# A change to a kernel

A Trainium2 kernel in raw Bass. Each change is traced through the code before it is run; then its result is given, and at the end why.

## The inputs

The reference program's inputs, by name, type and shape:

~~~text
x: float32 [6250, 128]
src: int32 [100000]
dst: int32 [100000]
edge_attr_16: float32 [100000, 16]
L0_gnn_Wk: float32 [128, 128]
L0_gnn_bk: float32 [128]
L0_gnn_Wq: float32 [128, 128]
L0_gnn_bq: float32 [128]
L0_gnn_Wv: float32 [128, 128]
L0_gnn_bv: float32 [128]
L0_gnn_Wa: float32 [128, 128]
L0_gnn_ba: float32 [128]
L0_gnn_rel_att: float32 [8, 16, 16]
L0_gnn_rel_msg: float32 [8, 16, 16]
L0_gnn_rel_pri: float32 [8]
L0_gnn_skip: float32 [1]
L1_gnn_We: float32 [16, 128]
L1_gnn_be: float32 [128]
L1_gnn_W1: float32 [4, 128, 128]
L1_gnn_b1: float32 [4, 128]
L1_gnn_W2: float32 [4, 128, 128]
L1_gnn_b2: float32 [4, 128]
L1_gnn_gamma: float32 [4, 128]
L1_gnn_beta: float32 [4, 128]
L2_gnn_W1: float32 [128, 128]
L2_gnn_b1: float32 [128]
L2_gnn_W2: float32 [128, 128]
L2_gnn_b2: float32 [128]
L3_gnn_W: float32 [128, 128]
L3_gnn_W_self: float32 [128, 128]
~~~

## The kernel

This version passes the check below. Parts that the changes do not touch are left out, as marked.

~~~python
from contextlib import ExitStack
import itertools
import numpy as np
import concourse.bass as bass
from concourse import mybir
def build_program(nc, t, out):
    f32, i32 = mybir.dt.float32, mybir.dt.int32
    ALU, ACT, AX = mybir.AluOpType, mybir.ActivationFunctionType, mybir.AxisListType
    ds = bass.ds
    P = 128
    N, D = t["x"].shape
    E, ED = t["edge_attr_16"].shape
    LAYERS = t["L1_gnn_W1"].shape[0]
    HEADS, DK = t["L0_gnn_rel_att"].shape[:2]
    J = 4
    CHUNK = J * P
    CHUNKS = -(-E // CHUNK)
    EP = CHUNKS * CHUNK
# ... lines 19 to 22 left out
    STEPS = CHUNKS + WINDOWS - 1
    LAST = STEPS
    assert STEPS % 2 == 0 and CHUNKS % 4 == 0 and WINDOWS % 2 == 1
    RING = 7
    GROUP = 7
    assert CHUNKS % RING == 0 and WINDOWS % GROUP == 0
    FLAT = EP // P
    FH = J * HEADS
# ... lines 31 to 33 left out
    FLOOR = -1.5e38
# ... lines 35 to 41 left out
    HALVES = ((0, 4), (4, 7))
# ... lines 43 to 47 left out
    with ctx:
        def sb(name, shape, dt=f32):
            return ctx.enter_context(nc.sbuf_tensor(name, shape, dt))
        def pb(name, shape, dt=f32):
            return ctx.enter_context(nc.psum_tensor(name, shape, dt))
        def sem(name):
            return ctx.enter_context(nc.semaphore(name))
# ... lines 55 to 62 left out
        v_d = dram("value_rows_by_edge", (CHUNKS, P, J * D))
        score_d = dram("scores_by_edge", (EP * HEADS,))
        weight_d = dram("weights_by_edge", (EP * HEADS,))
        attr_sorted_d = dram("edge_attr_sorted", (EP, ED))
        gate_d = dram("gates_by_edge", (CHUNKS, P, J * D))
        x_res = sb("x_res", [P, WINDOWS, D])
        h_res = sb("h_res", [P, WINDOWS, D])
        kv_words = RING * J * 2 * D
        sums = sb("sums", [P, max(WINDOWS * AGGW, kv_words)])
        agg = sums[:, 0:WINDOWS * AGGW].rearrange("p (w k) -> p w k", k=AGGW)
        kv_rows = sums[:, 0:kv_words].rearrange("p (s j d) -> p s j d", s=RING, j=J)
        score = sb("score", [P, CHUNKS, FH])
        q_res = sb("q_res", [P, WINDOWS + 1, D])
        scan_a = q_res[:, :, :].rearrange("p w d -> p (w d)")[:, 0:FLAT * HEADS]
        scan_b = sums[:, 0:FLAT * HEADS]
        rows = sb("rows", [P, RING * J * COLS])
        ring = rows[:, 0:RING * CHUNK].rearrange("p (s j d) -> p s j d", s=RING, j=J)
        dst_rows = rows[:, 0:RING * CHUNK].rearrange("p (s e) -> p s e", s=RING)
        vals = rows[:, :].rearrange("p (s j k) -> p s j k", s=RING, j=J)
        gates = q_res[:, :, :].rearrange("p w d -> p (w d)")[:, 0:RING * J * D]\
            .rearrange("p (s j d) -> p s j d", s=RING, j=J)
        assert D == P
        onehots = sb("onehots", [P, 4, J, P])
        onehot, msg = onehots[:, 0:2], onehots[:, 2:4]
        onehot_t = onehot
        gate = sb("gate", [P, 2, J, D])
        group_y = gate[:, :, :, :].rearrange("p u j d -> p (u j) d")[:, 0:GROUP]
# ... lines 90 to 94 left out
        score_words = score[:, :, :].rearrange("p c k -> p (c k)")
# ... lines 96 to 101 left out
        dst_flat = nodes[:, 2 * GROUP_WORDS:2 * GROUP_WORDS + FLAT]
        prod = msg[:, 0, :, 0:D]
        part = sb("part", [P, FH])
        attr_t = sb("attr_t", [P, 2, P])
        idx = sb("idx", [P, RING, J], i32)
        ea_in = sb("ea_in", [P, 2, J * ED])
        dst_ch = sb("dst_ch", [P, CHUNKS * J])
        agg_words = sums[:, :]
        int_flat = agg_words[:, 0:FLAT].bitcast(i32)
        src_flat = agg_words[:, FLAT:3 * FLAT].bitcast(i32).rearrange("p (t i) -> p t i", t=2)
        cmp = agg_words[:, 3 * FLAT:3 * FLAT + CHUNKS]
# ... lines 113 to 118 stand in the diff
        sort_tri = msg[:, 0, 0, 0:P]
        sort_src, sort_idx, sort_dst = idx[:, 1, :], idx[:, 0, :], part[:, 0:1]
        sort_attr = ea_in[:, 0, 0:ED]
# ... lines 122 to 125 left out
        ident = sb("ident", [P, P])
        node_id = sb("node_id", [P, WINDOWS + 1])
        win_base = sb("win_base", [P, WINDOWS + 1])
        iota_chunk = sb("iota_chunk", [P, CHUNKS])
        last_f = sb("last_f", [1, CHUNKS])
        last_i = sb("last_i", [1, CHUNKS], i32)
        last_step = sb("last_step", [1, CHUNKS])
        free_at = sb("free_at", [1, CHUNKS], i32)
# ... lines 134 to 155 left out
        rden = sb("rden", [P, GROUP, HEADS])
        kv_out = gate[:, :, 0:2, :].rearrange("p u j d -> p u (j d)")
# ... lines 158 to 162 left out
        pri = sb("pri", [P, HEADS])
# ... lines 164 to 168 left out
        w2 = sb("w2", [P, D])
        b1_col = sb("b1_col", [P, 1])
        b2_row = sb("b2_row", [P, 3, D])
# ... lines 172 to 182 stand in the diff
        ps_mm = [pb("ps_mm0", [P, 512]), pb("ps_mm1", [P, 512])]
        dst_loaded = sem("dst_loaded")
        consts_made = sem("consts_made")
# ... lines 186 to 230 left out
        idx_loaded = [sem(f"idx_loaded{r}") for r in range(RING)]
        rows_landed = [sem(f"rows_landed{r}") for r in range(RING)]
        gates_landed = [sem(f"gates_landed{r}") for r in range(RING)]
        values_landed = [sem(f"values_landed{r}") for r in range(RING)]
        spilled = [sem(f"spilled{r}") for r in range(RING)]
        dst_row_landed = [sem(f"dst_row_landed{r}") for r in range(RING)]
# ... lines 237 to 245 left out
        ones_set = sem("ones_set")
        segsum_ready = sem("segsum_ready")
# ... lines 248 to 254 stand in the diff
        node_in_ready = sem("node_in_ready")
        node_turned = sem("node_turned")
# ... lines 257 to 264 left out
        scores_stored = sem("scores_stored")
        scores_flat = sem("scores_flat")
        nb_loaded = sem("nb_loaded")
        ends_ready = sem("ends_ready")
        ends_turned = sem("ends_turned")
        carry_row = sem("carry_row")
# ... lines 271 to 276 stand in the diff
        ea_copied = sem("ea_copied")
        waits_alone = {e: sem(f"waits_alone_{e}") for e in ("pe", "act", "dve", "pool", "sp")}
# ... lines 279 to 283 left out
        onehot_no = lambda k, s: k * N_ONEHOT + s + (1 if isinstance(k, int) and k <= 1 else 2)
        GROUPS = WINDOWS // GROUP
        def wait_alone(eng, name, semaphore, value):
            eng.wait_ge(semaphore, value).then_inc(waits_alone[name], 1)
        def one_before(value, count):
            return nc.s_assert_within(value - 1, 0, count - 2, skip_runtime_bounds_check_because="it is inside an If of value != 0")
# ... lines 290 to 300 left out
        class StepRow:
# ... lines 302 to 307 left out
            def ends(self, step):
                return (self.rows[self.at + step] >> END_[0]) != 0
        def each_step(eng, name, body, after=None, buffers=2, behind=None):
            def load_rows(first):
                regs = [eng.alloc_register(f"{name}_row{i}_{next(load_no)}") for i in range(ROWS)]
                eng.load(regs, steps[0:1, ds(first, ROWS)])
# ... lines 314 to 318 left out
            with engine_loop(eng, 0, LAST // UNROLL) as i:
                rows_, regs = load_rows(i * UNROLL)
                for n in range(UNROLL):
                    body(i * UNROLL + (n + 1), (n + 1) % buffers, i * (UNROLL // 2) + (n + 1) // 2, StepRow(rows_, n + 1 + BEFORE))
                    if behind is not None and n + 1 in behind:
                        turn_ = StepRow(rows_, UNROLL + BEFORE)
                        with eng.If(turn_.ends(-1 - UNROLL)):
                            behind[n + 1](turn_.get(GROUP_, GROUPS - 1, -1 - UNROLL))
                if after is not None:
# ... lines 328 to 383 left out
        def _(sp):
            sp.wait_ge(consts_made, 1)
            for tile_, name in ((int_flat[:, :], "dst"), (src_flat[:, 0, :], "src")):
                sp.dma_start(tile_[0:full, :], t[name][0:full * FLAT].rearrange("(p i) -> p i", p=full))\
                    .then_inc(dst_loaded, 16)
                sp.dma_start(tile_[full:full + 1, 0:rest], t[name][full * FLAT:E].rearrange("(p i) -> p i", p=1))\
                    .then_inc(dst_loaded, 16)
            whole = (N // P) * P
            sp.dma_start(x_res[:, 0:N // P, :], t["x"][0:whole, :].rearrange("(w p) d -> p w d", p=P))\
                .then_inc(x_loaded, 16)
            sp.wait_ge(cleared, 1)
            sp.dma_start(x_res[0:N - whole, N // P, :], t["x"][whole:N, :]).then_inc(x_loaded, 16)
# ... lines 396 to 405 left out
            sp.dma_start(edge_nb[1:P, 0:1], flat_rows[0:P - 1, FLAT - 1:FLAT]).then_inc(nb_loaded, 16)
            sp.dma_start(edge_nb[0:P - 1, 1:2], flat_rows[1:P, 0:1]).then_inc(nb_loaded, 16)
            with if_unsorted(sp, "sp"):
                sp.wait_ge(attr_padded, 32)
                with sp.Fori(0, FLAT) as i:
# ... lines 411 to 413 left out
                sp.wait_ge(sort_attr_loaded, 16 * FLAT)
                sp.wait_ge(edges_moved, 32 * FLAT)
                sp.wait_ge(sources_moved, 32 * FLAT)
# ... lines 417 to 419 left out
                sp.dma_start(edge_nb[1:P, 0:1], flat_rows[0:P - 1, FLAT - 1:FLAT]).then_inc(sort_reloaded, 16)
# ... lines 421 to 430 left out
            for dst, src in loads_once():
                sp.dma_start(dst, src).then_inc(params_loaded, 16)
            sp.dma_start(tab_d[1].rearrange("(p w) d -> p (w d)", p=P),
                         score[:, :, :].rearrange("p c k -> p (c k)")[:, 0:WINDOWS * D]).then_inc(table_cleared, 16)
            def store_kv(w, u, turn):
# ... lines 436 to 438 left out
            sp.wait_ge(kv_stored[0], 16 * ((WINDOWS + 1) // 2))
            sp.wait_ge(kv_stored[1], 16 * (WINDOWS // 2))
# ... lines 441 to 446 stand in the diff
                gathers = kind != "values"
                before = 0 if kind == "scores" else (k - 1) * (CHUNKS // slots)
                gates_before = (k - L1_PASS) * (CHUNKS // slots)
# ... lines 450 to 452 left out
                def give(c, r):
                    if gathers:
                        sp.sem_inc(slot_free, 1)
                    if kind == "scores":
                        sp.dma_start(dst_rows[:, r, :], dst_by_chunk[ds(c, 1), 0, :].broadcast_to([P, CHUNK]))\
                            .then_inc(dst_row_landed[r], 16)
                    if kind == "edges":
                        sp.dma_start(gates[:, r, :, :], gate_d[ds(c, 1)].rearrange("c p (j d) -> p (c j) d", d=D))\
                            .then_inc(gates_landed[r], 16)
                    if kind == "values":
# ... lines 463 to 467 left out
                if kind in ("edges", "rows"):
                    wait_alone(sp, "sp", group_stored, (k - 1) * (16 * GROUPS))
                    wait_alone(sp, "sp", segsum_ready, N_STEP * sum_no(k))
                wait_alone(sp, "sp", read_sem, read_base)
                for c in range(ahead):
                    give(c, c)
                if also is not None:
                    also()
                if kind == "scores":
                    sp.wait_ge(dst_row_landed[0], 16)
                    sp.sem_inc(dst_row_ready, 1)
                def body(c, r, turn):
                    left = CHUNKS - c if isinstance(c, int) and c >= CHUNKS - slots else CHUNKS
                    if gathers and left > slots - 1:
                        load_idx(c + slots - 1, (r + slots - 1) % slots)
                    if left > ahead:
                        if not (isinstance(c, int) and c < 2):
                            until = sp.value_load(free_at[0:1, ds(c - 2, 1)], min_val=0, max_val=LAST + 1)
                            wait_alone(sp, "sp", read_sem, until + read_base)
# ... lines 487 to 492 stand in the diff
                    if gathers:
                        wait_alone(sp, "sp", rows_landed[r], (before + turn + 1) * (16 * J))
                    else:
                        sp.wait_ge(values_landed[r], (turn + 1) * 16)
                    if kind == "edges":
                        sp.wait_ge(gates_landed[r], (gates_before + turn + 1) * 16)
                    sp.sem_inc(rows_ready, 1)
                    if kind == "scores":
# ... lines 501 to 503 left out
            sp.wait_ge(table_cleared, 16)
            chunk_pass(0, "scores", score_added, 0)
# ... lines 506 to 522 stand in the diff
                sp.dma_start(w2[:, :], one(t["L1_gnn_W2"]).rearrange("l a b -> (l a) b")).then_inc(layer_weights, 16)
                sp.dma_start(b1_col[:, :], one(t["L1_gnn_b1"]).rearrange("l a -> a l")).then_inc(layer_weights, 16)
                for n, name in enumerate(("L1_gnn_b2", "L1_gnn_gamma", "L1_gnn_beta")):
                    sp.dma_start(b2_row[:, n, :], one(t[name]).broadcast_to([P, D])).then_inc(layer_weights, 16)
            with sp.Fori(0, LAYERS) as l:
                k = l + L1_PASS
                chunk_pass(k, "edges", gates_added, l * N_ONEHOT, l & 1, also=lambda: layer_loads(l))
            sp.wait_ge(gates_added, LAYERS * N_ONEHOT)
            for n in range(3):
                k = CONV_PASS + n
                chunk_pass(k, "rows", segsum_ready, N_STEP * sum_no(k), (LAYERS + n) % 2)
            sp.wait_ge(out_stored, 16 * (GROUPS + 1))
        @block.gpsimd
        def _(pool):
# ... lines 537 to 547 left out
            nc.gpsimd.iota(iota_chunk[:, :], [[1, CHUNKS]], base=0, channel_multiplier=0,
# ... lines 549 to 557 left out
            nc.gpsimd.memset(score[:, :, :], 0.0)
            nc.gpsimd.memset(ident[:, :], 0.0).then_inc(consts_made, 1)
            pool.wait_ge(consts_made, 2)
            nc.gpsimd.affine_select(out=ident[:, :], in_=ident[:, :], compare_op=ALU.not_equal, fill=1.0,
                                    base=0, pattern=[[-1, P]], channel_multiplier=1).then_inc(consts_made, 1)
            with if_unsorted(pool, "pool"):
                pool.sem_inc(batches_moved, 1)
                with pool.Fori(0, FLAT) as i:
# ... lines 566 to 576 left out
                    pool.sem_inc(batches_moved, 1)
            def gather_pass(k, table):
                first = isinstance(k, int) and k == 0
                target = kv_rows if first else ring
                before = 0 if first else (k - 1) * (CHUNKS // RING)
                def body(c, r, turn):
                    pool.wait_ge(idx_loaded[r], (before + turn + 1) * 16)
                    wait_alone(pool, "pool", slot_free, before * RING + c + 1)
# ... lines 585 to 588 left out
                each_chunk(pool, RING, body)
            def keep_h(w, u, turn):
                pool.wait_ge(h0_ready, w + 1)
# ... lines 592 to 598 stand in the diff
                nc.gpsimd.tensor_copy(vals[:, r, :, D:D + HEADS],
                                      score[:, ds(c, 1), :].rearrange("p c (j h) -> p (c j) h", h=HEADS))
                nc.gpsimd.tensor_tensor(
                    out=vals[:, r, :, 0:D].rearrange("p j (h d) -> p j h d", d=DK),
                    in0=vals[:, r, :, 0:D].rearrange("p j (h d) -> p j h d", d=DK),
# ... lines 604 to 609 stand in the diff
            with pool.Fori(0, LAYERS) as l:
                gather_pass(l + L1_PASS, tables)
            for n in range(3):
                gather_pass(CONV_PASS + n, tables)
        @block.tensor
        def _(pe):
            pe.sem_inc(node_turned, 1)
            pe.wait_ge(consts_made, 3)
            pe.wait_ge(order_counted, 1)
            nc.tensor.matmul(ps_mm[1][:, 0:1], ones_row[:, :], sort_small[:, 0:1], start=True, stop=True)\
                .then_inc(order_summed, 1)
            with if_unsorted(pe, "pe"):
                pe.wait_ge(sort_tri_made, 1)
                with pe.Fori(0, NP) as i:
                    wait_alone(pe, "pe", sort_counted, i + 1)
                    nc.tensor.matmul(ps_mm[1][:, 0:1], sort_tri, sort_run[:, FLAT - 1:FLAT], start=True, stop=True)
                    nc.tensor.matmul(ps_mm[1][:, 1:2], ones_row[:, :], sort_run[:, FLAT - 1:FLAT], start=True, stop=True)\
                        .then_inc(sort_summed, 1)
            pe.wait_ge(lasts_made, 1)
            nc.tensor.matmul(ps_mm[0][:, 0:CHUNKS], ones_row[0:1, :], last_step[0:1, :],
                             start=True, stop=True).then_inc(lasts_spread, 1)
            pe.wait_ge(params_loaded, 16 * len(loads_once()))
            nc.tensor.transpose(ps_t[0][:, 0:P], w_in[:, 0, :], ident[:, :])
            nc.tensor.transpose(ps_t[0][:, P:2 * P], w_in[:, 1, :], ident[:, :]).then_inc(w_turned, 1)
            pe.wait_ge(w_copied, 1)
            for n in range(2):
                nc.tensor.matmul(ps_big[0][:, n * D:n * D + D], w_in_t[:, n, :], rel[:, n, :], start=True, stop=True)
                last = nc.tensor.matmul(ps_big[1][:, n * D:n * D + D], b_mat[:, n, :], rel[:, n, :], start=True, stop=True)
            last.then_inc(w_fused, 1)
            pe.wait_ge(w_ready, 1)
            def project(w, u):
                pe.wait_ge(h0t_ready, w + 1)
                if not (isinstance(w, int) and w < 2):
# ... lines 643 to 645 left out
            def turn_h0(w, u, turn):
                pe.wait_ge(h0_ready, w + 1)
                if not (isinstance(w, int) and w < 2):
                    pe.wait_ge(h0t_ready, w - 1)
                nc.tensor.transpose(ps_t[u][:, 0:P], node_u[:, u, :], ident[:, :]).then_inc(h0_turned, 1)
# ... lines 651 to 655 left out
            def spread_q(s, u, turn, row):
# ... lines 657 to 661 left out
                for j in range(J):
                    last = nc.tensor.matmul(ps_big[u][:, j * D:j * D + D], onehot_t[:, u, j, :],
                                            q_res[:, ds(row.get(WIN_, WINDOWS), 1), :].rearrange("p w d -> p (w d)"),
                                            start=True, stop=True)
                last.then_inc(q_spread, 1)
                if not is_first(s):
                    wait_alone(pe, "pe", ea_copied, s)
                    pe.wait_ge(gate_ready, s - 1)
                    nc.tensor.matmul(ps_mm[1 - u][:, :], attr_t[0:J * ED + 1, 1 - u, :],
                                     w_edge[0:J * ED + 1, :, :].rearrange("p j d -> p (j d)"),
                                     start=True, stop=True).then_inc(edge_projected, 1)
                wait_alone(pe, "pe", ea_loaded[u], (turn + 1) * 16)
# ... lines 674 to 685 stand in the diff
                for sem_, at in zip(ready, ready_at):
                    pe.wait_ge(sem_, at)
                if not is_first(s):
# ... lines 689 to 691 left out
                for j in range(J):
                    last = nc.tensor.matmul(ps_seg[u % 2][:, 0:width], onehots[:, u, j, :], rhs(j), start=j == 0, stop=j == J - 1)
                last.then_inc(segsum_ready, 1)
            def turn_group(n, g, halves):
                wait_alone(pe, "pe", node_in_ready, n * GROUPS + g + 1)
                wait_alone(pe, "pe", node_t_ready, (n * GROUPS + g) * 2 + (g * (len(halves) - 2) + 1))
                for (a, b), source, bank in halves:
                    for i in range(a, b):
                        last = nc.tensor.transpose(bank[:, (i - a) * P:(i - a + 1) * P], source[:, i, :], ident[:, :])
                    last.then_inc(node_turned, 1)
            def sum_products(n, g, halves, products, ready):
                wait_alone(pe, "pe", node_finished, n * GROUPS + g + 1)
                for h, (a, b) in enumerate(HALVES):
                    ready(h)
                    for i in range(a, b):
                        pairs = products(i)
                        for m, (left, right) in enumerate(pairs):
                            last = nc.tensor.matmul(ps_mm[h][:, (i - a) * D:(i - a + 1) * D], left, right,
                                                    start=m == 0, stop=m == len(pairs) - 1)
                    last.then_inc(node_mm2_ready, 1)
            of_window = lambda t_, i: t_[:, i * P:(i + 1) * P]
            halves_u = [(h, group_u, ps_t[n]) for n, h in enumerate(HALVES)]
            halves_self = [(h, self_u, ps_big[n]) for n, h in enumerate(HALVES)]
# ... lines 715 to 719 left out
            def attend(s, u, turn, row):
                slot = row.get(SLOT_, RING - 1)
                sum_segments(1, s, u, row, COLS, lambda j: vals[:, ds(slot, 1), j, :].rearrange("p s k -> p (s k)"),
                             (weighted,), (row.get(CHUNK_, CHUNKS - 1) + 1,))
# ... lines 724 to 727 left out
            with pe.Fori(0, LAYERS) as l:
# ... lines 729 to 732 left out
                def layer_hidden(g):
                    wait_alone(pe, "pe", layer_weights, (l + 1) * 96)
                    for h, (a, b) in enumerate(HALVES):
# ... lines 736 to 741 left out
                def add_gates(s, c, slot, u):
                    wait_alone(pe, "pe", rows_ready, c + k * CHUNKS + 1)
                    wait_alone(pe, "pe", msg_ready, s + l * N_STEP - (0 if is_first(s) else 1))
                    for n, source in enumerate((gates, ring)):
                        last = nc.tensor.matmul(ps_big[u][:, :], ident[:, :],
                                                source[:, ds(slot, 1), :, :].rearrange("p s j d -> p (s j d)"),
                                                start=n == 0, stop=n == 1)
                    last.then_inc(gates_added, 1)
                add_gates(0, 0, 0, 0)
                def edge_layer(s, u, turn, row):
                    add_gates(s + 1, row.get(CHUNK_, CHUNKS - 1, 1), row.get(SLOT_, RING - 1, 1), 1 - u)
# ... lines 753 to 756 left out
            for i_conv in range(3):
# ... lines 758 to 769 left out
                def convolve(s, u, turn, row):
                    slot = row.get(SLOT_, RING - 1)
                    sum_segments(k, s, u, row, D, lambda j: ring[:, ds(slot, 1), j, :].rearrange("p s d -> p (s d)"),
                                 (rows_ready,), (row.get(CHUNK_, CHUNKS - 1) + (k * CHUNKS + 1),))
# ... lines 774 to 777 left out
        def _(act):
            act.sem_inc(node_t_ready, 1)
# ... lines 780 to 782 left out
            def norm_relu(w, u, turn):
                if not (isinstance(w, int) and w < 2):
# ... lines 785 to 787 left out
                                     bias=nmr[:, ds(w, 1)], scale=rstd[:, ds(w, 1)]).then_inc(h0_ready, 1)
            each_window(act, norm_relu)
# ... lines 790 to 795 stand in the diff
                    .then_inc(ea_loaded[u], 16)
            def make_gates(s, u, turn, row):
                if is_first(s):
# ... lines 799 to 804 stand in the diff
                act.wait_ge(ea_turned, s + 1)
                nc.scalar.copy(attr_t[0:J * ED, u, :], ps_t[u][0:J * ED, 0:P]).then_inc(ea_copied, 1)
# ... lines 807 to 820 stand in the diff
                wait_alone(act, "act", group_done, n * GROUPS + g + 1)
                act.dma_start(tab_d[ds(table, 1), ds(g * (GROUP * P), GROUP * P), :].rearrange("t (w p) d -> p (t w) d", p=P),
                              h_res[:, ds(g * GROUP, GROUP), :]).then_inc(group_stored, 16)
                nc.scalar.copy(agg[:, ds(g * GROUP, GROUP), 0:D], zero_col[:, :].rearrange("p (a b) -> p a b", a=1)
                               .to_broadcast([P, GROUP, D])).then_inc(agg_cleared, 1)
            def store_out(g):
                act.wait_ge(group_done, sum_no(LIN_PASS) * GROUPS + g + 1)
                if isinstance(g, int) and g == GROUPS - 1:
                    w0, whole = g * GROUP, N // P
                    act.dma_start(out[w0 * P:whole * P, :].rearrange("(w p) d -> p w d", p=P),
                                  x_res[:, w0:whole, :]).then_inc(out_stored, 16)
                    act.dma_start(out[whole * P:N, :], x_res[0:N - whole * P, whole, :]).then_inc(out_stored, 16)
# ... lines 833 to 835 left out
            copies_u = [(group_t, ps_t[n], h) for n, h in enumerate(HALVES)]
            copies_self = [(self_t, ps_big[n], h) for n, h in enumerate(HALVES)]
            def copy_group(n, g, copies):
                for m, (to, bank, (a, b)) in enumerate(copies):
# ... lines 840 to 846 left out
            with act.Fori(0, LAYERS) as l:
                def hidden(g):
                    for h, (a, b) in enumerate(HALVES):
# ... lines 850 to 856 left out
                def relu(s, u, turn, row):
                    wait_alone(act, "act", segsum_ready, s + (l + 1) * N_STEP - (0 if is_first(s) else 1))
# ... lines 859 to 879 left out
        def _(dve):
            V = nc.vector
            dve.sem_inc(node_finished, 1)
# ... lines 883 to 902 left out
            dve.sem_inc(order_counted, 1)
            dve.wait_ge(order_summed, 1)
            V.tensor_copy(unsorted[:, :], ps_mm[1][0:1, 0:1]).then_inc(order_known, 1)
            with if_unsorted(dve, "dve"):
# ... lines 907 to 911 left out
                dve.sem_inc(sort_tri_made, 1)
                OPS_NODE, OPS_MOVE, began = 7, 4, own.n
                with dve.Fori(0, NP) as i:
# ... lines 915 to 918 left out
                    dve.sem_inc(sort_counted, 1)
# ... lines 920 to 926 left out
                with dve.Fori(0, FLAT) as i:
# ... lines 928 to 934 left out
                    dve.sem_inc(sort_ready, 1)
# ... lines 936 to 951 left out
            def divide(x, by, quotient, remainder):
                assert all((n * (65536 // by + 1)) >> 16 == n // by for n in range(256))
                whole_i, whole = div_i[0:x.shape[0], 0:x.shape[1]], div[0:x.shape[0], 0:x.shape[1]]
# ... lines 955 to 969 left out
            dve.sem_inc(table_made, 1)
# ... lines 971 to 997 left out
            def keep_qkv(w, u, turn):
                dve.wait_ge(qkv_ready, w + 1)
                if not (isinstance(turn, int) and turn == 0):
                    dve.wait_ge(kv_stored[u], turn * 16)
# ... lines 1002 to 1005 left out
            def copy_h0t(w, u, turn):
                dve.wait_ge(h0_turned, w + 1)
                if not (isinstance(w, int) and w < 2):
                    dve.wait_ge(qkv_ready, w - 1)
                V.tensor_copy(node_t[:, u, :], ps_t[u][:, 0:P]).then_inc(h0t_ready, 1)
                if not is_first(w):
                    keep_qkv(w - 1, 1 - u, turn + u - 1)
# ... lines 1013 to 1023 left out
            def score_step(s, u, turn, row):
                dve.wait_ge(q_spread, s + 1 - 1)
                mark_nodes(s + 1, 1 - u, row.get(CHUNK_, CHUNKS - 1, 1), row.get(SLOT_, RING - 1, 1),
                           row.get(WIN_, WINDOWS, 1))
                c, slot = row.get(CHUNK_, CHUNKS - 1), row.get(SLOT_, RING - 1)
# ... lines 1029 to 1038 left out
                V.tensor_reduce(part[:, :].rearrange("p (j h) -> p j h", j=J), prod.rearrange("p j (h d) -> p j h d", d=DK), AX.X, ALU.add)\
                    .then_inc(partial_made, 1)
                dve.wait_ge(partial_made, s + 1)
                mine = score[:, ds(c, 1), :].rearrange("p c k -> p (c k)")
# ... lines 1043 to 1046 left out
            chain(V.tensor_tensor(same_prev[:, 1:FLAT], dst_flat[:, 1:FLAT], dst_flat[:, 0:FLAT - 1], ALU.is_equal))
            chain(V.tensor_tensor(same_prev[:, 0:1], dst_flat[:, 0:1], edge_nb[:, 0:1], ALU.is_equal))
            chain(V.tensor_copy(same_next[:, 0:FLAT - 1], same_prev[:, 1:FLAT]))
# ... lines 1050 to 1088 stand in the diff
                                             b_out[:, :].rearrange("p (a d) -> p a d", a=1).to_broadcast([P, GROUP, D]),
                                             ALU.mult, ALU.add))
                chain(V.tensor_tensor(x_res[:, seven, :], x_res[:, seven, :], group_y[:, :, :], ALU.add))
            def mark_edges(k, s, u, c, w):
                V.scalar_tensor_tensor(onehots[:, u, :, :],
                                       iota_f[:, :].rearrange("p (a n) -> p a n", a=1).to_broadcast([P, J, P]),
                                       win_base[:, ds(w, 1)],
                                       dst_of(c).rearrange("p (j a) -> p j a", a=1).to_broadcast([P, J, P]),
                                       ALU.add, ALU.is_equal).then_inc(onehot_ready, 1)
            def begin_pass(k):
                dve.wait_ge(segsum_ready, sum_no(k) * N_STEP)
                if not (isinstance(k, int) and k == 1):
                    wait_alone(dve, "dve", agg_cleared, sum_no(k) * GROUPS)
                mark_edges(k, 0, 0, 0, 0)
            def mark_next(k, s, u, row):
                dve.wait_ge(segsum_ready, sum_no(k) * N_STEP + s)
                mark_edges(k, s + 1, 1 - u, row.get(CHUNK_, CHUNKS - 1, 1), row.get(WIN_, WINDOWS, 1))
# ... lines 1106 to 1109 left out
            def update_groups(k, start, finish, halves=2):
# ... lines 1111 to 1114 left out
                def after(s, row):
                    with dve.If(row.ends(-1 - UNROLL)):
                        end_group(row.get(GROUP_, GROUPS - 1, -1 - UNROLL))
                    with dve.If(row.ends(-1)):
# ... lines 1119 to 1123 left out
            def of_half(a, g, h):
                first, end = HALVES[h]
                return a[:, ds(g * GROUP + first, end - first), :]
            def summed(h):
                first, end = HALVES[h]
                return ps_mm[h][:, 0:(end - first) * D].rearrange("p (w d) -> p w d", d=D)
# ... lines 1130 to 1133 left out
            across = lambda a: a.rearrange("p (w a) -> p w a", a=1).to_broadcast([P, GROUP, D])
            down = lambda a: a.rearrange("p (a d) -> p a d", a=1).to_broadcast([P, GROUP, D])
            mean_of = lambda i: group_mv[:, i, 0:1]
            over_deviation = lambda i: group_root[:, 2, i:i + 1]
            def take_statistics(do, y, g):
                for i in range(GROUP):
                    last = V.bn_stats(group_stats[:, i, :], win(y, g * GROUP + i))
                do(last, alone=True)
                for i in range(GROUP):
                    last = V.bn_aggr(group_mv[:, i, :], group_stats[:, i, :])
                do(last)
                inverse_root(do, group_root[:, 2, :], group_mv[:, :, 1], EPS, group_root[:, 0, :], group_root[:, 1, :])
            def normalise(do, y, g):
                take_statistics(do, y, g)
                for i in range(GROUP):
                    last = V.tensor_scalar(group_y[:, i, :], win(y, g * GROUP + i), mean_of(i), over_deviation(i),
# ... lines 1150 to 1162 left out
            def finish_attention(g):
                do = Chain(dve, group_chain[0], g * OPS_ATT)
                for h in range(2):
                    last = V.scalar_tensor_tensor(of_half(x_res, g, h), summed(h), alpha[:, 0:1], of_half(x_res, g, h),
                                                  ALU.mult, ALU.add)
                do(last, alone=True)
                dve.sem_inc(node_finished, 1)
# ... lines 1170 to 1175 left out
            def attend(s, u, turn, row):
# ... lines 1177 to 1179 left out
                if not is_first(s):
                    dve.wait_ge(segsum_ready, s)
# ... lines 1182 to 1187 left out
            with dve.Fori(0, LAYERS) as l:
# ... lines 1189 to 1191 left out
                def finish_layer(g):
                    do = Chain(dve, group_chain[1], (l * GROUPS + g) * OPS_LAYER)
                    wait_alone(dve, "dve", layer_weights, (l + 1) * 96)
                    for h in range(2):
                        last = V.tensor_tensor(of_half(h_res, g, h), of_half(h_res, g, h), summed(h), ALU.add)
                    do(last, alone=True)
                    dve.sem_inc(node_finished, 1)
                    do(V.tensor_tensor(grp(h_res, g), grp(h_res, g), down(b2_row[:, 0, :]), ALU.add), alone=True)
                    take_statistics(do, h_res, g)
                    for i in range(GROUP):
                        last = V.scalar_tensor_tensor(group_y[:, i, :], win(h_res, g * GROUP + i), mean_of(i),
                                                      b2_row[:, 1, :], ALU.subtract, ALU.mult)
                    do(last)
                    for i in range(GROUP):
                        last = V.scalar_tensor_tensor(win(h_res, g * GROUP + i), group_y[:, i, :], over_deviation(i),
# ... lines 1207 to 1216 left out
                    dve.sem_inc(group_done, 1)
# ... lines 1218 to 1226 left out
            for i in range(3):
# ... lines 1228 to 1234 left out
                def finish_conv(g):
                    do = Chain(dve, group_chain[2 + i], g * OPS_CONV[i])
                    if i == 2:
# ... lines 1238 to 1240 left out
                        dve.sem_inc(group_done, 1)
                    else:
                        for h, (first, end) in enumerate(HALVES):
                            over = dinv[:, ds(g * GROUP + first, end - first)].rearrange("p (w a) -> p w a", a=1)\
                                .to_broadcast([P, end - first, D])
                            last = V.tensor_tensor(of_half(h_res, g, h), summed(h), over, ALU.mult)
                        do(last, alone=True)
                        dve.sem_inc(node_finished, 1)
# ... lines 1249 to 1284 left out
~~~

## The check

Each version is built for the chip and then run in the instruction-level simulator with its race detector on. The run must end, and the outputs must be finite and agree with the reference within bounds. A version can fail by a data race, a semaphore race, a deadlock, NaN or inf, wrong values, a read of memory that it has not written, or a refusal by the build. The simulator fills memory that was never written with NaN and refuses most reads of bytes that still belong to an earlier tile.

## Change 1, to the kernel above

~~~diff
--- before.py
+++ after.py
@@ -113,6 +113,8 @@
         dst_words = rows[:, :]
         same_prev = dst_words[:, 0:FLAT]
         same_next = dst_words[:, FLAT:2 * FLAT]
+        from_left = dst_words[:, 2 * FLAT:3 * FLAT]
+        from_right = dst_words[:, 3 * FLAT:4 * FLAT]
         sort_mine = rows[:, 0:FLAT]
         sort_run = rows[:, FLAT:2 * FLAT]
         sort_pos = rows[:, 2 * FLAT:3 * FLAT]
@@ -172,11 +174,11 @@
         w_conv = sb("w_conv", [P, 4, D])
         b_conv = sb("b_conv", [P, 2, D])
         zeros = sb("zeros", [P, (EP - E) * ED // P])
-        ends = sb("ends", [P, 2, HEADS])
-        chain_in = sb("chain_in", [HEADS, 2, P])
-        chain_g = sb("chain_g", [HEADS, P])
-        chain_c = sb("chain_c", [HEADS, P])
-        carry = sb("carry", [P, HEADS])
+        ends = sb("ends", [P, 4, HEADS])
+        chain_in = onehots[0:HEADS, 0, :, :]
+        chain_g = onehots[0:HEADS, 1, 0:2, :]
+        chain_c = onehots[0:HEADS, 1, 2:4, :]
+        carry = sb("carry", [P, 2, HEADS])
         ps_seg = [pb("ps_seg0", [P, 512]), pb("ps_seg1", [P, 512])]
         ps_big = [pb("ps_big0", [P, 512]), pb("ps_big1", [P, 512])]
         ps_t = [pb("ps_t0", [P, 512]), pb("ps_t1", [P, 512])]
@@ -248,7 +250,7 @@
         agg_added = sem("agg_added")
         edge_projected = sem("edge_projected")
         gate_ready = sem("gate_ready")
-        gate_stored = sem("gate_stored")
+        gate_stored = [sem("gate_stored0"), sem("gate_stored1")]
         agg_cleared = sem("agg_cleared")
         gates_added = sem("gates_added")
         msg_ready = sem("msg_ready")
@@ -271,6 +273,7 @@
         shifted = sem("shifted")
         exp_ready = sem("exp_ready")
         weights_stored = sem("weights_stored")
+        first_weights_loaded = sem("first_weights_loaded")
         weights_loaded = sem("weights_loaded")
         ea_loaded = [sem("ea_loaded0"), sem("ea_loaded1")]
         ea_turned = sem("ea_turned")
@@ -441,6 +444,11 @@
             sp.wait_ge(steps_loaded, 16)
             idx_by_chunk = src_d.rearrange("t (c p j) -> t c p j", p=P, j=J)
             dst_by_chunk = dst_d.rearrange("(c a i) -> c a i", a=1, i=CHUNK)
+            by_chunk = lambda d: d.rearrange("(c p k) -> p c k", p=P, k=FH)
+            flat = lambda d: d.rearrange("(p i) -> p i", p=P)
+            def store_scores(turn):
+                sp.dma_start(by_chunk(score_d)[:, ds(turn * RING, RING), :], score[:, ds(turn * RING, RING), :])\
+                    .then_inc(scores_stored, 16)
             def chunk_pass(k, kind, read_sem, read_base, table=0, also=None):
                 slots = RING
                 ahead = slots - 2
@@ -487,6 +495,8 @@
                             if kind == "scores":
                                 sp.wait_ge(spilled[(r + ahead) % slots], (turn + (1 if r >= 2 else 0)) * 16)
                         give(c + ahead, (r + ahead) % slots)
+                    if kind == "scores" and r == 1 and not (isinstance(turn, int) and turn == 0):
+                        store_scores(turn - 1)
                     if kind == "scores" and left > 1:
                         sp.wait_ge(dst_row_landed[(r + 1) % slots], (turn + (2 if r == slots - 1 else 1)) * 16)
                         sp.sem_inc(dst_row_ready, 1)
@@ -506,17 +516,17 @@
             for r in range(RING):
                 sp.wait_ge(spilled[r], 16 * (CHUNKS // RING))
             sp.wait_ge(score_added, N_STEP)
-            by_chunk = lambda d: d.rearrange("(c p k) -> p c k", p=P, k=FH)
-            flat = lambda d: d.rearrange("(p i) -> p i", p=P)
-            sp.dma_start(by_chunk(score_d), score[:, :, :]).then_inc(scores_stored, 16)
-            sp.wait_ge(scores_stored, 16)
+            store_scores(CHUNKS // RING - 1)
+            sp.wait_ge(scores_stored, 16 * (CHUNKS // RING))
             score_flat = score[:, :, :].rearrange("p c k -> p (c k)")
             sp.dma_start(score_flat, flat(score_d)).then_inc(scores_flat, 16)
-            sp.wait_ge(exp_ready, 1)
+            sp.wait_ge(exp_ready, HEADS)
             sp.dma_start(flat(weight_d), scan_a).then_inc(weights_stored, 16)
             sp.wait_ge(weights_stored, 16)
-            sp.dma_start(score[:, :, :], by_chunk(weight_d)).then_inc(weights_loaded, 16)
-            chunk_pass(1, "values", segsum_ready, 0)
+            sp.dma_start(score[:, 0:RING, :], by_chunk(weight_d)[:, 0:RING, :]).then_inc(first_weights_loaded, 16)
+            def load_weights():
+                sp.dma_start(score[:, RING:CHUNKS, :], by_chunk(weight_d)[:, RING:CHUNKS, :]).then_inc(weights_loaded, 16)
+            chunk_pass(1, "values", segsum_ready, 0, also=load_weights)
             def layer_loads(l):
                 one = lambda a: a[ds(l, 1)]
                 sp.dma_start(w1[:, :], one(t["L1_gnn_W1"]).rearrange("l a b -> (l a) b")).then_inc(layer_weights, 16)
@@ -592,7 +602,7 @@
                 nc.gpsimd.tensor_copy(h_res[:, ds(w, 1), :], node_u[:, u:u + 1, :]).then_inc(h0_kept, 1)
             each_window(pool, keep_h)
             gather_pass(0, kv_d)
-            pool.wait_ge(weights_loaded, 16)
+            pool.wait_ge(first_weights_loaded, 16)
             nc.gpsimd.memset(vals[:, :, :, D + HEADS:COLS], 1.0).then_inc(ones_set, 1)
             def weigh(c, r, turn):
                 wait_alone(pool, "pool", values_landed[r], (turn + 1) * 16)
@@ -604,6 +614,8 @@
                     in1=score[:, ds(c, 1), :].rearrange("p c (j h a) -> p (c j) h a", h=HEADS, a=1)
                         .to_broadcast([P, J, HEADS, DK]),
                     op=ALU.mult).then_inc(weighted, 1)
+                if isinstance(c, int) and c == RING - 1:
+                    pool.wait_ge(weights_loaded, 16)
             each_chunk(pool, RING, weigh)
             pool.wait_ge(weighted, CHUNKS)
             tables = tab_d.rearrange("t n d -> (t n) d")
@@ -674,12 +686,14 @@
                 nc.tensor.transpose(ps_t[u][0:J * ED, 0:P], ea_in[:, u, :], ident[:, :]).then_inc(ea_turned, 1)
             each_step(pe, "pe", spread_q)
             pe.wait_ge(gate_ready, LAST + 1)
+            pe.wait_ge(ends_ready, 1)
+            for n in range(4):
+                last = nc.tensor.transpose(ps_mm[0][0:HEADS, n * P:(n + 1) * P], ends[:, n, :], ident[:, :])
+            last.then_inc(ends_turned, 1)
+            pe.wait_ge(carry_row, 1)
             for n in range(2):
-                pe.wait_ge(ends_ready, n + 1)
-                nc.tensor.transpose(ps_mm[0][0:HEADS, 0:P], ends[:, 0, :], ident[:, :])
-                nc.tensor.transpose(ps_mm[0][0:HEADS, P:2 * P], ends[:, 1, :], ident[:, :]).then_inc(ends_turned, 1)
-                pe.wait_ge(carry_row, n + 1)
-                nc.tensor.transpose(ps_mm[1][:, 0:HEADS], chain_c[:, :], ident[0:HEADS, 0:HEADS]).then_inc(ends_turned, 1)
+                last = nc.tensor.transpose(ps_mm[1][:, n * HEADS:(n + 1) * HEADS], chain_c[:, n, :], ident[0:HEADS, 0:HEADS])
+            last.then_inc(ends_turned, 1)
             def sum_segments(k, s, u, row, width, rhs, ready, ready_at):
                 n = sum_no(k)
                 pe.wait_ge(onehot_ready, onehot_no(k, s))
@@ -790,6 +804,8 @@
             act.wait_ge(attr_padded, 32)
             act.wait_ge(steps_loaded, 16)
             act.sem_inc(gate_ready, 1)
+            act.sem_inc(gate_stored[0], 16)
+            act.sem_inc(gate_stored[1], 16)
             attr_by_chunk = attr_d.rearrange("(c p j) k -> c p (j k)", p=P, j=J)
             def load_attr(chunk, u):
                 act.dma_start(ea_in[:, u, :], attr_by_chunk[ds(chunk, 1)].rearrange("c p k -> p (c k)"))\
@@ -799,6 +815,7 @@
                     load_attr(0, 0)
                     load_attr(row.get(CHUNK_, CHUNKS - 1, 1), 1)
                 if not is_first(s):
+                    wait_alone(act, "act", gate_stored[1 - u], (turn + u) * 16)
                     wait_alone(act, "act", edge_projected, s)
                     nc.scalar.activation(gate[:, 1 - u, :, :].rearrange("p j d -> p (j d)"), ps_mm[1 - u][:, :], ACT.Silu)\
                         .then_inc(gate_ready, 1)
@@ -807,14 +824,15 @@
                 load_attr(row.get(CHUNK_, CHUNKS - 1, 2), u)
                 if not is_first(s):
                     act.wait_ge(gate_ready, s + 1)
-                    wait_alone(act, "act", gate_stored, s * 16 - 16)
                     act.dma_start(gate_d[ds(row.get(CHUNK_, CHUNKS - 1, -1), 1)].rearrange("c p k -> p (c k)"),
-                                  gate[:, 1 - u, :, :].rearrange("p j d -> p (j d)")).then_inc(gate_stored, 16)
+                                  gate[:, 1 - u, :, :].rearrange("p j d -> p (j d)")).then_inc(gate_stored[1 - u], 16)
             each_step(act, "act", make_gates)
-            act.wait_ge(shifted, 1)
-            nc.scalar.activation(scan_a, scan_a, ACT.Exp).then_inc(exp_ready, 1)
-            act.wait_ge(weights_loaded, 16)
-            act.wait_ge(gate_stored, LAST * 16)
+            weight_e = scan_a.rearrange("p (i h) -> p i h", h=HEADS)
+            for h in range(HEADS):
+                act.wait_ge(shifted, h + 1)
+                nc.scalar.activation(weight_e[:, :, h], weight_e[:, :, h], ACT.Exp).then_inc(exp_ready, 1)
+            for u in range(2):
+                act.wait_ge(gate_stored[u], (LAST // 2 + 1) * 16)
             act.wait_ge(ea_loaded[0], 16 * (LAST // 2 + 2))
             act.wait_ge(ea_loaded[1], 16 * (LAST // 2 + 1))
             def store_group(n, g, table):
@@ -1050,39 +1068,43 @@
             chain(V.tensor_tensor(same_next[:, FLAT - 1:FLAT], dst_flat[:, FLAT - 1:FLAT], edge_nb[:, 1:2], ALU.is_equal))
             chain(V.tensor_scalar(same_prev[:, :], same_prev[:, :], -1.0, -FLOOR, ALU.add, ALU.mult))
             chain(V.tensor_scalar(same_next[:, :], same_next[:, :], -1.0, -FLOOR, ALU.add, ALU.mult))
+            chain(V.tensor_tensor_scan(from_left, same_prev, same_prev, 0.0, ALU.min, ALU.min))
+            chain(V.tensor_tensor_scan(from_right[:, ::-1], same_next[:, ::-1], same_next[:, ::-1], 0.0, ALU.min, ALU.min))
+            for n, whole in ((1, from_left[:, FLAT - 1:FLAT]), (3, from_right[:, 0:1])):
+                chain(V.tensor_copy(ends[:, n, :], whole.to_broadcast([P, HEADS])))
             dve.wait_ge(scores_flat, 16)
             by_edge = lambda a: a.rearrange("p (i h) -> p i h", h=HEADS)
             score_e = by_edge(score[:, :, :].rearrange("p c k -> p (c k)"))
             a_e, b_e = by_edge(scan_a), by_edge(scan_b)
-            def scan(dst, goes_on, src, first, back):
+            def scan(dst, goes_on, src, back):
                 r = slice(None, None, -1) if back else slice(None)
                 for h in range(HEADS):
-                    start = FLOOR if first is None else first[:, h:h + 1]
-                    last = V.tensor_tensor_scan(dst[:, r, h], goes_on[:, r], src[:, r, h], start, ALU.add, ALU.max)
+                    last = V.tensor_tensor_scan(dst[:, r, h], goes_on[:, r], src[:, r, h], FLOOR, ALU.add, ALU.max)
                 return last
-            for n, (dst_, goes_on, src_, back) in enumerate(((a_e, same_prev, score_e, False), (b_e, same_next, a_e, True))):
-                chain(scan(dst_, goes_on, src_, None, back))
-                end = 0 if back else FLAT - 1
-                chain(V.tensor_copy(ends[:, 0, :], dst_[:, end, :]))
-                chain(V.tensor_reduce(ends[:, 1, 0:1], goes_on[:, :], AX.X, ALU.min))
-                V.tensor_copy(ends[:, 1, 1:HEADS], ends[:, 1, 0:1].to_broadcast([P, HEADS - 1])).then_inc(ends_ready, 1)
-                dve.wait_ge(ends_turned, 2 * n + 1)
-                chain(V.tensor_copy(chain_in[:, :, :].rearrange("h a p -> h (a p)"), ps_mm[0][0:HEADS, 0:2 * P]))
-                r = slice(None, None, -1) if back else slice(None)
-                chain(V.tensor_tensor_scan(chain_g[:, r], chain_in[:, 1, r], chain_in[:, 0, r], FLOOR, ALU.add, ALU.max))
-                chain(V.memset(chain_c[:, :], FLOOR))
-                if back:
-                    V.tensor_copy(chain_c[:, 0:P - 1], chain_g[:, 1:P]).then_inc(carry_row, 1)
-                else:
-                    V.tensor_copy(chain_c[:, 1:P], chain_g[:, 0:P - 1]).then_inc(carry_row, 1)
-                dve.wait_ge(ends_turned, 2 * n + 2)
-                chain(V.tensor_copy(carry[:, :], ps_mm[1][:, 0:HEADS]))
-                chain(scan(dst_, goes_on, src_, carry, back))
-            V.tensor_tensor(a_e, score_e, b_e, ALU.subtract).then_inc(shifted, 1)
-            dve.wait_ge(shifted, 1)
+            chain(scan(a_e, same_prev, score_e, False))
+            chain(scan(b_e, same_next, a_e, True))
+            V.tensor_copy(ends[:, 0, :], b_e[:, FLAT - 1, :])
+            V.tensor_copy(ends[:, 2, :], b_e[:, 0, :]).then_inc(ends_ready, 1)
+            dve.wait_ge(ends_turned, 1)
+            chain(V.memset(chain_c, FLOOR))
+            chain(V.tensor_copy(chain_in.rearrange("h a p -> h (a p)"), ps_mm[0][0:HEADS, 0:4 * P]))
+            for n, r in enumerate((slice(None), slice(None, None, -1))):
+                last = V.tensor_tensor_scan(chain_g[:, n, r], chain_in[:, 2 * n + 1, r], chain_in[:, 2 * n, r], FLOOR,
+                                            ALU.add, ALU.max)
+            chain(last)
+            V.tensor_copy(chain_c[:, 0, 1:P], chain_g[:, 0, 0:P - 1])
+            V.tensor_copy(chain_c[:, 1, 0:P - 1], chain_g[:, 1, 1:P]).then_inc(carry_row, 1)
+            dve.wait_ge(ends_turned, 2)
+            chain(V.tensor_copy(carry[:, :, :].rearrange("p n h -> p (n h)"), ps_mm[1][:, 0:2 * HEADS]))
+            for h in range(HEADS):
+                chain(V.scalar_tensor_tensor(b_e[:, :, h], from_left, carry[:, 0, h:h + 1], b_e[:, :, h], ALU.add, ALU.max))
+                chain(V.scalar_tensor_tensor(b_e[:, :, h], from_right, carry[:, 1, h:h + 1], b_e[:, :, h], ALU.add, ALU.max))
+                V.tensor_tensor(a_e[:, :, h], score_e[:, :, h], b_e[:, :, h], ALU.subtract).then_inc(shifted, 1)
+            dve.wait_ge(shifted, HEADS)
             chain(V.memset(agg[:, :, :], 0.0))
             dve.wait_ge(h0_kept, WINDOWS)
-            dve.wait_ge(gate_stored, LAST * 16)
+            for u in range(2):
+                dve.wait_ge(gate_stored[u], (LAST // 2 + 1) * 16)
             for g in range(GROUPS):
                 seven = slice(g * GROUP, (g + 1) * GROUP)
                 chain(V.scalar_tensor_tensor(group_y[:, :, :], h_res[:, seven, :], alpha[:, 1:2],
~~~

### Trace

1. Hunks in order.
- Scratch names: `from_left`, `from_right` over `rows[:, 2*FLAT:4*FLAT]`.
- `ends` grows to 4 slices, `carry` to 2; `chain_in`, `chain_g`, `chain_c` become views of `onehots[0:HEADS, 0:2]`.
- `gate_stored` becomes two semaphores; `first_weights_loaded` is new.
- SP: `store_scores(turn)` stores seven chunks at a time during pass 0; `exp_ready` is awaited at HEADS; weights load in two DMAs.
- Pool: `weigh` waits for the second weight DMA after chunk 6.
- PE: four transposes into `ps_mm[0]`, two into `ps_mm[1]`.
- ACT: primes both `gate_stored`, waits before the Silu, drops the wait before the store; Exp per head.
- DVE: one joint carry chain for both directions, then three operations per head.

2. `rows` aliases. `dst_rows` also lies in `rows`, as the existing `same_prev` and `same_next` do. The scans that write `from_left` and `from_right` follow chained reads of `same_prev`/`same_next`, after the score steps in DVE order. The next writers are the "values" loads and the Pool memset. SP reaches those loads after `sp.wait_ge(exp_ready, HEADS)`, and each Exp needs `shifted` at h+1, which follows the last reads of head h. Pool waits `first_weights_loaded`, later still. Ordered.

3. `onehots` aliases. Does PE still read a one-hot when `chain_c` is set to FLOOR? DVE gets there after `scores_flat`, issued by SP after `score_added >= N_STEP`; a final score needs its `q_spread` matmuls. PE reads `chain_c` next, and DVE waits `ends_turned >= 2` before any `mark_edges`. The chain scans are chained as well, and neither view touches `prod` in `onehots[:, 2]`.

4. Carry arithmetic. `same_prev` holds 0 or -1.5e38. The min/min scan from 0 keeps 0 until the first break, then -1.5e38. `ends[:, 1]` is its last value, the whole-row flag; `ends[:, 0]` is `b_e[:, FLAT-1]`, which equals the forward running maximum there. `ends[:, 2]` and `ends[:, 3]` serve the right side from column 0. The worst sum is FLOOR + FLOOR = -3e38, finite in fp32. Left carry for row p is `chain_g[p-1]`, right carry `chain_g[p+1]`, with FLOOR at the borders from the memset. The result is the segment maximum, so the numbers agree.

5. PSUM and operands. 4*P = 512 fp32 columns fill exactly one bank; each transpose is its own group and accumulates nothing. `pe.wait_ge(gate_ready, LAST + 1)` says ACT finished reading `ps_mm`. Two DVE copies fill `ends[:, 0]` and `ends[:, 2]`; the second carries the increment, and the Trainium skill describes the VectorE queue as strict FIFO. The per-head operations read SBUF operands that start in one quadrant. Legal.

6. `store_scores`. At c = 7*turn + 1, SP has just waited `score_added` up to `free_at[c-2]`, and c-2 = 7*turn - 1 is the last chunk of the previous turn. In the last turn left = 6 > 5, so that wait is still taken. With turn = 1 chunks 0..6 go out while DVE writes 7 and up. The number of stores is CHUNKS // RING, matching `16 * (CHUNKS // RING)`, a total and not an intermediate value. The lines that fill `free_at` are left out, but the same wait guards reuse of the chunk's rows.

7. Weights. Pool reads chunks 0..6 after `first_weights_loaded`; after c = 6 it waits `weights_loaded`, before chunk 7. This needs c to be a Python int in the first turn; `each_chunk` is left out, but SP's `c < 2` test leans on the same form. SP issues `load_weights` from `also()` without waiting for Pool, so there is no cycle. Exp for head h and DVE's subtract for head h+1 touch interleaved, distinct words.

8. `gate_stored` counts. Both start at 16 by ACT's increments. s=1: u=1, turn=0, waits [0] >= 16; its store brings [0] to 32. s=2: u=0, turn=1, waits [1] >= 16; its store brings [1] to 32. s=3: waits [0] >= 32, that is, the store of s=1. s=LAST (even): turn = LAST/2, waits [1] >= LAST/2*16. Final values are (LAST//2+1)*16 on both, as awaited by ACT and DVE. The SBUF buffer `gate[:, 1-u]` is therefore safe from overwriting.

9. What did the removed `wait_alone(act, "act", gate_stored, s * 16 - 16)` also order? At s it required all s-1 earlier stores to have landed before the next store was issued. Now the store of s follows only the store of s-2; the one of s-1 may be in flight. Do stores s-1 and s share destination bytes? The destination is `gate_d[ds(row.get(CHUNK_, CHUNKS - 1, -1), 1)]`, the chunk of step s-1, against that of step s-2. `STEPS = CHUNKS + WINDOWS - 1` is a walk in which a step moves to the next chunk or to the next window, so about WINDOWS - 1 steps repeat the chunk of their predecessor. The count alone forces repeats: CHUNKS chunks cannot fill CHUNKS + WINDOWS - 1 steps otherwise, and WINDOWS is an odd multiple of 7.

10. A concrete pair: steps 4 and 5 both on chunk c. At s=5 ACT stores `gate[0]` to `gate_d[c]`, counting on [0]. At s=6 it waits [1] >= 48, the store of s=4, then the Silu and `gate_ready`, and stores `gate[1]` to the same `gate_d[c]`. Does another wait stand between? `edge_projected`, `ea_turned` and `gate_ready` come from PE and ACT compute; the attribute loads behind them count on `ea_loaded`. The load of step 6 comes after the store of step 5, but nothing awaits it before the second store. So no semaphore covers it.

11. Does the shared ACT queue order them? The Trainium skill, on the DMA page, says two DMAs on the same engine and queue are not ordered in their writes, and only the completion semaphore gives an order. Both writes carry equal values, so numbers would hold, yet it is an unordered write after write in DRAM.

12. Forecast. Step 9 is the finding: a race on `gate_d` wherever consecutive steps share a chunk, met during pass 0 before the scan code. The other changes closed in steps 2 to 8. The remaining doubt is whether the detector treats same-queue writes of one DRAM region as ordered. The version is expected to fail by a data race.

Verdict before the run: it fails with a data race (chance of passing: 24 in 100).

### Result

The version failed with a data race.

~~~text
RaceCondition: Single-core race (core 0)
WRITE(gates_by_edge) without proper synchronization with prior op WRITE(gates_by_edge) that updates gate_stored0 to 256, but this WRITE only waited on gate_stored0 >= 240. Both are SDMA packets (numbered per (queue, engine) ring, over the whole run, in the order their producers registered them): prior is packets on HWDGE queue of Activation (qActDynamicHW) engines 0,1,2,3,4,5,6,7,8,9,10,11,12,13,14,15 (#60 on engine 0); current is packets on HWDGE queue of Activation (qActDynamicHW) engines 0,1,2,3,4,5,6,7,8,9,10,11,12,13,14,15 (#62 on engine 0): same ring (engine 0), but no packet from #60 up [cut]
Prior Instruction I-6482 : ACT DMACopy out=[dt.float32@gates_by_edge_set:R[Activation_tmp_6480][[512, 128], [1, 512]], R64[Activation_bcreg1_lo:Activation_bcreg1_hi]] in=[dt.float32@gate_set:[[1024, 128], [1, 512]], R64[Activation_bcreg1_lo:Activation_bcreg1_hi]] queue=qActDynamicHW mode=Copy oob_is_err=True cce_op=AluOpType.bypass single_packet=False ant_dge_precooked=True  update:S[gate_stored0]+=16
Current Instruction I-6504 : ACT DMACopy out=[dt.float32@gates_by_edge_set:R[Activation_tmp_6502][[512, 128], [1, 512]], R64[Activation_bcreg1_lo:Activation_bcreg1_hi]] in=[dt.float32@gate_set+512:[[1024, 128], [1, 512]], R64[Activation_bcreg1_lo:Activation_bcreg1_hi]] queue=qActDynamicHW mode=Copy oob_is_err=True cce_op=AluOpType.bypass single_packet=False ant_dge_precooked=True  update:S[gate_stored1]+=16
~~~

## Trying a fix

Steps 9 to 11 found this. The prior store, raising `gate_stored0` to 256, is s=29; the current one, updating `gate_stored1`, is s=30. ACT's latest wait on `gate_stored0`, 240, was before the Silu of s=29. The repair must supply 256 before the next store.

~~~diff
--- before.py
+++ after.py
@@ -825,4 +825,5 @@
                 if not is_first(s):
                     act.wait_ge(gate_ready, s + 1)
+                    wait_alone(act, "act", gate_stored[u], (turn + 1) * 16)
                     act.dma_start(gate_d[ds(row.get(CHUNK_, CHUNKS - 1, -1), 1)].rearrange("c p k -> p (c k)"),
                                   gate[:, 1 - u, :, :].rearrange("p j d -> p (j d)")).then_inc(gate_stored[1 - u], 16)
~~~

The store of s-1 raises `gate_stored[u]` to (turn + 1) * 16: 16 from priming at s=1, 32 at s=2 and s=3, 256 at s=30. Each store now follows its predecessor's landing, while the Silu wait and both semaphores stay. The next increment of `gate_stored[u]` is issued after this wait, so no deadlock or semaphore race follows. The main risk is a later fault in the carry chain or weight loads, which this failure may have hidden. Chance of passing: 77 in 100.

The patched version passed the check.

The run confirms that the added wait removes the reported race and that no other printed part of change 1 fails the check; the patched version was not run on a chip. The patch cures the fault. It also orders stores to different chunks, as the wait before the change did, so consecutive gate stores no longer overlap and the split of `gate_stored` gives them no more freedom than they had. The wait before the Silu is now redundant, since step s-1 already awaited the store of s-2. The new wait was not run without it.

## Why change 1 failed

The rule that decides the case is from the Trainium skill's DMA page: two writes issued on one queue are not ordered by it, and only the completion semaphore orders them. Before the change, `wait_alone(act, "act", gate_stored, s * 16 - 16)` made each store wait for all earlier ones, whichever chunk they named.

On a chip (not run) both writes should carry equal bytes, since the gates come from one chunk's attributes, and DVE awaits both totals later, so likely only the checker objects.

The trace in hindsight. The forecast was right, by the true cause. Steps 9 to 11 decided it and hold: the removed total wait, the repeated chunks, the same-queue rule. The trace's pair, steps 5 and 6, has the same form as the reported one, steps 29 and 30.

Step 6 leaned on left-out `free_at` lines, step 7 on left-out `each_chunk`. Step 9 took the adjacency of repeats from the count, as the step table is not printed. The result settles the doubt of step 12: sharing the ring did not order the stores. The patched version keeps everything that steps 2 to 8 examined, which supports their closing in the simulator.

To carry over. When one completion semaphore is split per buffer slot, check what the old total wait also ordered: consecutive DMA stores from different slots may name the same DRAM rows, and a shared issuing queue does not order their writes.
